# A change to a kernel

A Trainium2 kernel in raw Bass. Each change is traced through the code before it is run; then its result is given, and at the end why.

## The inputs

The reference program's inputs, by name, type and shape:

~~~text
x: float32 [2, 512, 256]
ctx_768: float32 [2, 1024, 192]
L0_attn_w1: float32 [256, 256]
L0_attn_b1: float32 [256]
L0_attn_ww: float32 [496, 256]
L0_attn_bw: float32 [496]
L0_attn_w2: float32 [256, 256]
L0_attn_b2: float32 [256]
L0_attn_gamma: float32 [256]
L0_attn_beta: float32 [256]
L0_xattn_g_x: float32 [256]
L0_xattn_b_x: float32 [256]
L0_xattn_g_c: float32 [192]
L0_xattn_b_c: float32 [192]
L0_xattn_Wq: float32 [256, 1024]
L0_xattn_Wk: float32 [192, 1024]
L0_xattn_Wv: float32 [192, 1024]
L0_xattn_Wo: float32 [1024, 256]
L0_ffn_bn_gamma: float32 [256]
L0_ffn_bn_beta: float32 [256]
L0_ffn_w_q: float32 [2048, 256]
L0_ffn_keys_p: float32 [8, 64, 2, 128]
L0_ffn_down: float32 [16384, 256]
L0_ffn_up: float32 [16384, 256]
L1_attn_w_ln_z: float32 [256, 256]
L1_attn_b_ln_z: float32 [256]
L1_attn_w_dt: float32 [256, 256]
L1_attn_b_dt: float32 [256]
L1_attn_w_y: float32 [256, 256]
L1_attn_b_y: float32 [256]
L1_attn_w_yact: float32 [256, 256]
L1_attn_b_yact: float32 [256]
L1_attn_h0: float32 [256]
L1_attn_w_fc: float32 [1024, 256]
L1_attn_b_fc: float32 [1024]
L1_attn_w_fcact: float32 [1024, 256]
L1_attn_b_fcact: float32 [1024]
L1_attn_w_out: float32 [256, 1024]
L1_attn_b_out: float32 [256]
L1_attn_g_sio: float32 [256]
L1_attn_g_ffn: float32 [256]
L1_xattn_q_w: float32 [256, 256]
L1_xattn_q_b: float32 [256]
L1_xattn_kv_w: float32 [192, 512]
L1_xattn_kv_b: float32 [512]
L1_xattn_proj_w: float32 [256, 256]
L1_xattn_proj_b: float32 [256]
L1_ffn_n1_w: float32 [256]
L1_ffn_n2_w: float32 [256]
L1_ffn_wq: float32 [256, 256]
L1_ffn_wk: float32 [256, 256]
L1_ffn_wv: float32 [256, 256]
L1_ffn_wo: float32 [256, 256]
L1_ffn_qn_w: float32 [16]
L1_ffn_kn_w: float32 [16]
L1_ffn_gate_w: float32 [4, 256]
L1_ffn_e0_up: float32 [512, 256]
L1_ffn_e0_down: float32 [256, 512]
L1_ffn_e1_w1: float32 [512, 256]
L1_ffn_e1_w2: float32 [512, 256]
L1_ffn_e1_down: float32 [256, 512]
L1_ffn_e2_l1: float32 [512, 256]
L1_ffn_e2_l2: float32 [512, 512]
L1_ffn_e2_l3: float32 [512, 512]
L1_ffn_e2_l4: float32 [256, 512]
L1_ffn_e3_down: float32 [256, 256]
L1_ffn_e3_up: float32 [512, 256]
L1_ffn_e3_out: float32 [256, 512]
~~~

## The kernel

This version passes the check below. Parts that the changes do not touch are left out, as marked.

~~~python
from contextlib import ExitStack
import concourse.bass as bass
import numpy as np
from concourse import mybir
from concourse.alu_op_type import AluOpType as ALU
ACT = mybir.ActivationFunctionType
AX = mybir.AxisListType
F32 = mybir.dt.float32
U32 = mybir.dt.uint32
P = 128
BATCH, SEQ, DIM = 2, 512, 256
TOKENS = BATCH * SEQ
TILES = TOKENS // P
SEQ_TILES = SEQ // P
DC = DIM // P
# ... lines 16 to 18 left out
BANK = 512
# ... lines 20 to 23 left out
PICKS = PK_HEADS * TOP
FF, HID, GATES = 1024, 512, 4
MASKED = 64
# ... lines 27 to 29 left out
    def sb(self, name, shape, dtype=F32):
        return self.ctx.enter_context(self.nc.sbuf_tensor(f"{self.stage}_{name}", shape, dtype))
    def sem(self, name):
        return self.nc.alloc_semaphore(f"{self.stage}_{name}")
# ... lines 34 to 36 left out
        self.banks = [tensor[:, n * BANK:(n + 1) * BANK] for n in range(8)]
# ... lines 38 to 52 left out
    def link(self, instruction, scratch=None):
# ... lines 54 to 70 left out
    made = names.sem("ident_steps")
    with nc.Block() as block:
        @block.gpsimd
        def _(pool):
            chain = Chain(pool, made)
            chain.link(pool.memset(ident[:], 0.0))
            chain.link(pool.affine_select(out=ident[:], in_=ident[:], compare_op=ALU.not_equal, fill=1.0,
                                          base=0, pattern=[[-1, P]], channel_multiplier=1))
    return ident
NORM_SEMS = ("steps", "variance_ready", "root_ready", "rows_ready", "turned", "bank_read")
def norm(nc, stage, psum, ident, src, width, eps, centre=True, out_tok=None, out_feat=None,
         kw=P, gain=None, shift=None, loads=None, loaded=None, src_in=None):
    bank = psum.banks
    tiles = src.shape[1]
    chunks = width // kw
# ... lines 86 to 101 left out
                def _(sync):
                    loads(sync)
# ... lines 104 to 150 left out
                def _(pe):
                    for n, (g, c) in enumerate(groups):
                        if n >= 2:
                            bank_read.wait(pe, n - 1)
                        for k in range(per_bank):
                            t = g * per_bank + k
                            rows_ready.wait(pe, t + 1)
                            last = pe.transpose(bank[n % 2][0:kw, k * P:(k + 1) * P],
                                                normed[:, t, c * kw:(c + 1) * kw], ident[:])
                        last.then_inc(turned.semaphore, 1)
# ... lines 161 to 168 left out
    bank = psum.banks
# ... lines 170 to 192 left out
        weights_in = names.sem("weights_in")
# ... lines 194 to 264 left out
            def _(act):
                for n in range(DC * 2):
                    g, c = n // DC, n % DC
                    act.wait_ge(h_turned, n + 1)
                    act.activation(ht[:, c, g * BANK:(g + 1) * BANK], bank[2 + n % 2][:], ACT.Copy).then_inc(ht_ready, 1)
                for t in range(TILES):
                    act.wait_ge(shifted, t + 1)
                    act.activation(logits[:, t % 2], logits[:, t % 2], ACT.Exp).then_inc(exped, 1)
                for n in range(DC * 2):
                    g, c = n // DC, n % DC
                    act.wait_ge(conv_turned, n + 1)
                    act.activation(convt[:, c, g * BANK:(g + 1) * BANK], bank[2 + n % 2][:],
                                   ACT.Copy).then_inc(convt_ready, 1)
# ... lines 278 to 327 left out
            def _(dve):
                steps = Chain(dve, names.sem("residual_steps"))
                for op, row in ((ALU.mult, gamma), (ALU.add, beta)):
                    steps.link(dve.tensor_tensor(conv[:], conv[:], over_tiles(row, TILES), op))
                steps.link(dve.tensor_tensor(x[:], x[:], conv[:], ALU.add))
F32R = mybir.dt.float32r
QUAD = 4
HEAD = DIM // HEADS
# ... lines 336 to 344 left out
        self.first, self.turn, self.per_turn = self.done, turn, per_turn
# ... lines 346 to 356 left out
        self.nc, self.ident, self.psum, self.bank = nc, ident, psum, psum.banks
# ... lines 358 to 482 left out
        before = [None]
# ... lines 484 to 703 left out
            def _(pool):
                self.pool(pool)
            @block.tensor
            def _(pe):
                self.tensor(pe)
            @block.scalar
            def _(act):
                self.scalar(act)
            @block.vector
            def _(dve):
                self.vector(dve)
def project(nc, names, psum, ident, attended, w, w_in, acc, add_from=0, load=None):
    bank = psum.banks
    chunks = w.shape[1]
    turned = names.sb("attended_t", [P, chunks, TOKENS])
    made, taken, projected = (names.sem(f"project_{n}") for n in ("made", "taken", "projected"))
# ... lines 720 to 722 left out
            def _(sync):
                sync.dma_start(w[:], load).then_inc(w_in[0], 16)
# ... lines 725 to 743 left out
        def _(act):
            for n in range(BATCH * chunks):
                g, c = divmod(n, chunks)
                act.wait_ge(made, n + 1)
                act.activation(turned[:, c, g * BANK:(g + 1) * BANK], bank[n % 4], ACT.Copy).then_inc(taken, 1)
        @block.vector
        def _(dve):
            for pair in range(TILES // 2):
                dve.wait_ge(projected, pair + 1)
                rows = acc[:, 2 * pair:2 * pair + 2, add_from:]
                dve.tensor_tensor(rows, rows, by_tile(bank[4 + pair])[:, :, add_from:], ALU.add)
WIDE = 64
class WideAttention(StreamedAttention):
    def __init__(self, nc, names, psum, ident, z, c, v, dram):
        self.nc, self.ident, self.psum, self.bank = nc, ident, psum, psum.banks
        self.z, self.c, self.v, self.dram = z, c, v, dram
# ... lines 760 to 774 left out
        self.values = names.sb("values", [P, 2, self.key_tiles, WIDE])
# ... lines 776 to 785 left out
        self.weights_in = [names.sem(f"weights_{n}_in") for n in range(2)]
# ... lines 787 to 810 left out
        def load(head, slot):
            for kind, name in (("q", "Wq"), ("k", "Wk")):
                sync.dma_start(self.loaded_w[kind][:, slot], self.dram[f"L0_xattn_{name}"][head]).then_inc(
                    self.weights_in[slot], 16)
# ... lines 815 to 820 left out
    def pool(self, pool):
        for n, (dst, value) in enumerate(((self.k_ones[WIDE:, :, :].bitcast(F32), 1.0),
                                          (self.q_low[WIDE:, :, :].bitcast(F32), 0.0), (self.ones[:], 1.0))):
# ... lines 824 to 853 left out
        def pack_values(turn, h):
# ... lines 855 to 858 left out
            rows = self.v[:, b * self.key_tiles:(b + 1) * self.key_tiles, bass.ds(turn * P + h // 2 * WIDE, WIDE)]
            pool.tensor_copy(self.values[:, h % 2], rows).then_inc(self.values_packed, 1)
        def add_probs(turn, h, step):
# ... lines 862 to 867 left out
            if step == 1:
                before = self.probs[:, 0, :]
            else:
                before = self.prob_sums[:]
                pool.wait_ge(self.summed, self.count(turn, h, 0, n_sums, step - 1))
            pool.tensor_tensor(self.prob_sums[:], before, self.probs[:, step, :], ALU.add).then_inc(self.summed, 1)
            if step == self.n_steps - 1:
                pool.wait_ge(self.summed, self.count(turn, h, 0, n_sums, step))
                first, second = self.prob_sums[:, 0:BANK], self.prob_sums[:, BANK:]
# ... lines 877 to 889 left out
    def tensor(self, pe):
        fills = Fills()
        before = [None]
# ... lines 893 to 906 left out
        three = ((0, 0), (0, 1), (1, 0))
        def project(turn, h, kind, n=0):
# ... lines 909 to 912 left out
            def by_feature(x, first, chunks):
                def emit(dst):
                    terms = [(c, i, j) for c in range(chunks) for i, j in three]
# ... lines 916 to 926 left out
        def rows(turn, h):
# ... lines 928 to 939 left out
        def scores(turn, h, tile, piece):
            if not self.exists(turn, h, 2):
                return
            buffer = (h + 2) % QUAD
# ... lines 944 to 965 left out
        def values(turn, h, j):
# ... lines 967 to 969 left out
            buffer = (h + ahead) % 2
# ... lines 971 to 1016 left out
    def scalar(self, act):
        scale = WIDE ** -0.5
        def slot(turn, h):
            buffer = (h + 3) % QUAD
# ... lines 1021 to 1040 left out
    def vector(self, dve):
# ... lines 1042 to 1063 left out
        def low_parts(turn, h, kind, n=0):
            if not self.exists(turn, h, 3):
                return
            buffer = (h + 3) % QUAD
# ... lines 1068 to 1072 left out
            else:
                dve.wait_ge(self.k_high_ready, self.count(turn, h, 3, self.k_fills, n + 1))
                half = self.k_both[WIDE:, buffer, n * BANK:(n + 1) * BANK]
                dve.tensor_tensor(half, self.bank[7][WIDE:, :], half.bitcast(F32), ALU.subtract).then_inc(self.k_taken, 1)
        def unit_outputs(turn, h):
# ... lines 1078 to 1085 left out
            first = b * self.key_tiles
# ... lines 1087 to 1109 left out
            def _(sync):
                self.sync(sync)
            @block.gpsimd
            def _(pool):
                self.pool(pool)
            @block.tensor
            def _(pe):
                self.tensor(pe)
            @block.scalar
            def _(act):
                self.scalar(act)
            @block.vector
            def _(dve):
                self.vector(dve)
def cross_attention(nc, dram, psum, ident, x):
    with ExitStack() as ctx:
# ... lines 1126 to 1132 left out
        with ExitStack() as early:
# ... lines 1134 to 1148 left out
            norm(nc, "cross_norm_x", psum, ident, y, DIM, 1e-5, out_feat=zt, gain=gx, shift=bx,
                 loaded=(affine_in, 64))
            norm(nc, "cross_norm_c", psum, ident, ctx_rows, CTX, 1e-5, out_feat=ct, kw=CK, gain=gc, shift=bc,
                 loaded=(affine_in, 64), src_in=(ctx_in, 16))
# ... lines 1153 to 1155 left out
                def _(act):
                    act.wait_ge(wv_in, 16)
                    for parts, src, k in halves:
                        act.activation(parts[0][:, k, :], src[:, k, :], ACT.Copy).then_inc(high_ready, 1)
                @block.vector
                def _(dve):
                    for n, (parts, src, k) in enumerate(halves):
                        dve.wait_ge(high_ready, n + 1)
                        dve.tensor_tensor(parts[1][:, k, :], src[:, k, :], parts[0][:, k, :].bitcast(F32), ALU.subtract)
# ... lines 1165 to 1169 left out
        project(nc, names, psum, ident, attended, wo, (wo_in, 16), x, load=dram["L0_xattn_Wo"])
def all_values(nc, names, psum, c, v, parts):
    bank = psum.banks
    made = names.sem("values_made")
    taken = {0: names.sem("taken_act"), 1: names.sem("taken_dve")}
    fills = [(t, half) for t in range(CTX_TILES) for half in range(HEADS * WIDE // BANK)]
    with nc.Block() as block:
        @block.tensor
        def _(pe):
            for n, (t, half) in enumerate(fills):
                if n >= 4:
                    pe.wait_ge(taken[n % 2], (n - 4) // 2 + 1)
                terms = [(k, i, j) for k in range(2) for i, j in ((0, 0), (0, 1), (1, 0))]
                for m, (k, i, j) in enumerate(terms):
                    last = pe.matmul(bank[n % 4], c[i][:, k, t * P:(t + 1) * P],
                                     parts[j][:, k, half * BANK:(half + 1) * BANK],
                                     start=m == 0, stop=m == len(terms) - 1)
                last.then_inc(made, 1)
        @block.scalar
        def _(act):
            for n, (t, half) in enumerate(fills):
                if n % 2 == 0:
                    act.wait_ge(made, n + 1)
                    act.activation(v[:, t, half * BANK:(half + 1) * BANK], bank[n % 4], ACT.Copy).then_inc(taken[0], 1)
        @block.vector
        def _(dve):
            for n, (t, half) in enumerate(fills):
                if n % 2:
                    dve.wait_ge(made, n + 1)
                    dve.tensor_copy(v[:, t, half * BANK:(half + 1) * BANK], bank[n % 4]).then_inc(taken[1], 1)
def product_key_experts(nc, dram, psum, ident, x):
    bank = psum.banks
    sides = 2 * PK_HEADS
    slots = EXPERTS // P
    cols = 16
    blocks = P // 2 // cols
    with ExitStack() as ctx:
# ... lines 1207 to 1212 left out
        made, gelued = names.sem("made"), names.sem("gelued")
# ... lines 1214 to 1216 left out
        with ExitStack() as early:
# ... lines 1218 to 1220 left out
            with ExitStack() as earliest:
                first = Names(nc, earliest, "picks_first")
# ... lines 1223 to 1249 left out
        with nc.Block() as block:
            @block.tensor
            def _(pe):
                def weights(tile):
# ... lines 1254 to 1289 left out
            def _(act):
                act.wait_ge(summed, SEQ_TILES)
                for m in range(slots):
                    act.wait_ge(made, slots + m + 1)
                    act.activation(gates[:, m, :], bank[4 + m % 4], ACT.Gelu).then_inc(gelued, 1)
            @block.gpsimd
            def _(pool):
                pool.iota(row_numbers[:], pattern=[[1, P]], base=0, channel_multiplier=0,
                          allow_small_or_imprecise_dtypes=True).then_inc(numbered, 1)
                for side in range(2):
                    pool.wait_ge(numbered, side + 1)
                    pool.iota(col_numbers[side * P // 2:(side + 1) * P // 2, :], pattern=[[1, 2 * slots]],
                              base=-side * slots, channel_multiplier=0,
                              allow_small_or_imprecise_dtypes=True).then_inc(numbered, 1)
                with pool.Fori(0, TILES) as tile:
                    for u in range(deep):
                        pool.wait_ge(rows_compared, tile * deep + u + 1)
                        weight = chosen[:, tile, 2, u * cols:(u + 1) * cols].unsqueeze(2).to_broadcast([P, cols, P])
                        pool.tensor_tensor(rows_hot[:, u], rows_hot[:, u], weight, ALU.mult).then_inc(rows_ready, 1)
            @block.vector
            def _(dve):
# ... lines 1311 to 1315 left out
                first, second = chosen[:, 0:TILES, 0, :], chosen[:, 0:TILES, 1, :]
# ... lines 1317 to 1330 left out
                with dve.Fori(0, BATCH) as b:
# ... lines 1332 to 1342 left out
                    for tile in range(SEQ_TILES):
                        dve.wait_ge(summed, b * SEQ_TILES + tile + 1)
                        rows = x[:, bass.ds(b * SEQ_TILES + tile, 1), :].rearrange("p t d -> p (t d)")
# ... lines 1346 to 1359 left out
        def _(pool):
            pool.iota(iota_side[:], pattern=[[1, PK_KEYS]], base=0, channel_multiplier=0,
                      allow_small_or_imprecise_dtypes=True)
        @block.tensor
        def _(pe):
            pe.wait_ge(wq_in, 16)
            pe.wait_ge(keys_in, 16)
            for c in range(DC):
                for side in range(sides):
                    n, k = divmod(c * sides + side, 8)
                    last = pe.matmul(bank[n][:, k * PK_KEYS:(k + 1) * PK_KEYS], wq[:, side, c * P:(c + 1) * P],
                                     keys[:, side, :], start=True, stop=True)
                    if k == 7:
                        last.then_inc(fused_made, 1)
        @block.scalar
        def _(act):
            act.wait_ge(spread_ready, 1)
            act.activation(root[:], spread[:], ACT.Sqrt).then_inc(root_ready, 1)
            for n in range(DC * sides // 8):
                c, part = divmod(n, sides // 8)
                act.wait_ge(fused_made, n + 1)
                act.activation(fused[:, c, part * BANK:(part + 1) * BANK], bank[n], ACT.Copy)
# ... lines 1382 to 1400 left out
def pick(nc, names, psum, ident, xnt, fused, chosen, iota_side, yt, down, gates, down_in, made, gelued):
    bank = psum.banks
# ... lines 1403 to 1406 left out
    which = names.sb("which", [P, 2, sides, TOP], U32)
# ... lines 1408 to 1414 left out
    found = names.sb("found", [P, 2, 3, 2, PICKS])
    scores_made, scores_ready, best_ready = names.sem("scores_made"), names.sem("scores_ready"), names.sem("best_ready")
    found_ready, turned, taken = names.sem("found_ready"), names.sem("turned"), names.sem("taken")
# ... lines 1418 to 1546 left out
def gated_scan(nc, dram, psum, ident, x):
    bank = psum.banks
    with ExitStack() as ctx:
# ... lines 1550 to 1559 left out
        with ExitStack() as early:
            inner = Names(nc, early, "scan_early")
            kinds = ("ln_z", "dt", "yact", "y")
# ... lines 1563 to 1572 left out
            made, acted, negated = inner.sem("made"), inner.sem("acted"), inner.sem("negated")
# ... lines 1574 to 1587 left out
            norm(nc, "scan_rms", psum, ident, y, DIM, 1e-6, centre=False, out_feat=xnt, gain=gains[:, 0],
                 loaded=(gains_in, 16))
            spots = [(m, b) for m in range(DC) for b in range(BATCH)]
            with nc.Block() as block:
# ... lines 1592 to 1618 left out
                def _(act):
# ... lines 1620 to 1626 left out
                    for m, b in spots:
# ... lines 1628 to 1630 left out
                        act.activation(keep[:, m, b * BANK:(b + 1) * BANK], bank[n % 4], ACT.Sigmoid,
                                       bias=minus_dt[:, m:m + 1], scale=-1.0).then_inc(acted, 1)
                        n += 1
                    for m, b in spots:
                        act.wait_ge(made, n + 1)
                        act.activation(act_y[:, m, b * BANK:(b + 1) * BANK], bank[n % 4], ACT.Silu,
                                       bias=bias["yact"][:, m:m + 1]).then_inc(acted, 1)
                        n += 1
                @block.vector
                def _(dve):
                    chain = Chain(dve, dve_steps)
                    dve.wait_ge(square_in, 16 * 9)
                    dve.tensor_scalar(minus_dt[:], bias["dt"][:], -1.0, None, ALU.mult).then_inc(negated, 1)
                    for n, (m, b) in enumerate(spots):
                        part = slice(b * BANK, (b + 1) * BANK)
                        dve.wait_ge(acted, 4 + n + 1)
                        chain.link(dve.tensor_tensor(open_z[:, m, part], open_z[:, m, part], open_dt[:, m, part], ALU.mult))
                        dve.tensor_tensor_scan(h[:, m, part], keep[:, m, part], open_z[:, m, part], h0[:, m:m + 1],
                                               ALU.mult, ALU.add).then_inc(scanned, 1)
                    for n, (m, b) in enumerate(spots):
                        part = slice(b * BANK, (b + 1) * BANK)
                        dve.wait_ge(acted, 8 + n + 1)
                        dve.wait_ge(y_made, n + 1)
                        dve.scalar_tensor_tensor(out=gated[:, m, part], in0=bank[4 + n], scalar=bias["y"][:, m:m + 1],
                                                 in1=act_y[:, m, part], op0=ALU.add, op1=ALU.mult).then_inc(gated_ready, 1)
                    for pair in range(TILES // 2):
                        both = slice(2 * pair, 2 * pair + 2)
                        dve.wait_ge(turned, pair + 1)
                        dve.tensor_tensor(y[:, both, :], y[:, both, :], by_tile(bank[pair]), ALU.add).then_inc(added, 1)
        norm(nc, "scan_rms_ff", psum, ident, y, DIM, 1e-6, centre=False, out_feat=xnt, gain=gains[:, 1],
             loaded=(gains_in, 16))
        hidden = names.sb("hidden", [P, FF // P, TOKENS])
        act_h = names.sb("act_h", [P, 2, BANK])
        made_act, acted = names.sem("ff_made_act"), names.sem("ff_acted")
        made, multiplied, out_made, stored = (names.sem(n) for n in ("ff_made", "ff_multiplied", "ff_out_made", "ff_stored"))
        steps = names.sem("ff_steps")
        jobs = [(b, f) for b in range(BATCH) for f in range(FF // P)]
        with nc.Block() as block:
            @block.tensor
            def _(pe):
                pe.wait_ge(ff_in, 16 * 5)
                for n, (b, f) in enumerate(jobs):
                    part = slice(b * BANK, (b + 1) * BANK)
                    if n >= 2:
                        pe.wait_ge(acted, n - 1)
# ... lines 1676 to 1684 left out
                    last.then_inc(made, 1)
                pe.wait_ge(multiplied, len(jobs))
# ... lines 1687 to 1694 left out
            def _(act):
                act.wait_ge(ff_in, 16 * 5)
                for n, (b, f) in enumerate(jobs):
                    act.wait_ge(made_act, n + 1)
                    if n >= 2:
                        act.wait_ge(multiplied, n - 1)
                    act.activation(act_h[:, n % 2, :], bank[n % 2], ACT.Silu, bias=b_ff[:, 1, f:f + 1]).then_inc(acted, 1)
            @block.vector
            def _(dve):
# ... lines 1704 to 1707 left out
                for n, (b, f) in enumerate(jobs):
                    dve.wait_ge(acted, n + 1)
                    dve.wait_ge(made, n + 1)
                    dve.scalar_tensor_tensor(out=hidden[:, f, b * BANK:(b + 1) * BANK], in0=bank[2 + n % 2],
                                             scalar=b_ff[:, 0, f:f + 1], in1=act_h[:, n % 2, :], op0=ALU.add,
                                             op1=ALU.mult).then_inc(multiplied, 1)
                for pair in range(TILES // 2):
                    both = slice(2 * pair, 2 * pair + 2)
                    dve.wait_ge(out_made, pair + 1)
                    dve.tensor_tensor(x[:, both, :], x[:, both, :], by_tile(bank[4 + pair]), ALU.add).then_inc(stored, 1)
def small_cross_attention(nc, dram, psum, ident, x):
    bank = psum.banks
    with ExitStack() as ctx:
# ... lines 1721 to 1726 left out
        with ExitStack() as early:
# ... lines 1728 to 1733 left out
            loaded = inner.sem("loaded")
# ... lines 1735 to 1737 left out
            def loads(sync):
                for dst, name in ((ct, "ctx_t"), (wkv, "L1_xattn_kv_w"), (wq, "L1_xattn_q_w")):
                    sync.dma_start(dst[:], dram[name]).then_inc(loaded, 16)
# ... lines 1741 to 1744 left out
            with nc.Block() as block:
                @block.tensor
                def _(pe):
                    pe.wait_ge(loaded, 16 * 6)
# ... lines 1749 to 1762 left out
                def _(dve):
                    dve.wait_ge(loaded, 16 * 6)
                    for t in range(CTX_TILES):
                        dve.wait_ge(kv_made, t + 1)
                        dve.tensor_tensor(kv[:, t, :], bank[t % 4], bkv[:], ALU.add).then_inc(kv_ready, 1)
                    for pair in range(TILES // 2):
                        dve.wait_ge(q_made, pair + 1)
                        dve.tensor_tensor(q[:, 2 * pair:2 * pair + 2, :], by_tile(bank[4 + pair]), over_tiles(bq, 2),
                                          ALU.add).then_inc(q_ready, 1)
# ... lines 1772 to 1778 left out
                def _(act):
                    for t in range(CTX_TILES):
                        act.wait_ge(kv_ready, t + 1)
                        act.activation(kh[:, t, :], kv[:, t, 0:DIM], ACT.Copy).then_inc(k_high, 1)
                    for pair in range(TILES // 2):
                        some = slice(2 * pair, 2 * pair + 2)
                        act.wait_ge(q_ready, pair + 1)
                        act.activation(qh[:, some, :], q[:, some, :], ACT.Copy, scale=HEAD ** -0.5).then_inc(q_high, 1)
                @block.gpsimd
                def _(pool):
                    for t in range(CTX_TILES):
                        pool.wait_ge(k_high, t + 1)
                        pool.tensor_tensor(kl[:, t, :], kv[:, t, 0:DIM], kh[:, t, :].bitcast(F32), ALU.subtract)
# ... lines 1792 to 1795 left out
def last_block(nc, dram, psum, ident, x):
    with ExitStack() as ctx:
# ... lines 1798 to 1801 left out
        with ExitStack() as early:
# ... lines 1803 to 1812 left out
            project(nc, inner, psum, ident, [attended[:, t, :] for t in range(TILES)], wo,
                    (wo_in, 16), y, add_from=MASKED)
        mixture(nc, dram, psum, ident, x, y, gains, gains_in)
def normed_heads(nc, dram, psum, ident, x, y, qkv, high, low, gains, gains_in, wo, wo_in):
    bank = psum.banks
    with ExitStack() as ctx:
        names = Names(nc, ctx, "heads_early")
        ht = names.sb("ht", [P, DC, TOKENS])
# ... lines 1821 to 1826 left out
        loaded = names.sem("loaded")
        made, taken, power_ready, root_ready, steps, rows_ready, high_ready = (
            names.sem(n) for n in ("made", "taken", "power_ready", "root_ready", "steps", "rows_ready", "high_ready"))
        def loads(sync):
            sync.dma_start(gains[:], dram["L1_ffn_gains"]).then_inc(gains_in, 16)
            sync.dma_start(w[:], dram["L1_ffn_wqkv"]).then_inc(loaded, 16)
            load_row(sync, head_gain[:], dram["L1_ffn_head_gain"], loaded)
            sync.dma_start(wo[:], dram["L1_ffn_wo"]).then_inc(wo_in, 16)
        norm(nc, "last_norm", psum, ident, x, DIM, 1e-5, out_tok=y, loads=loads)
        norm(nc, "last_rms", psum, ident, y, DIM, 1.1920929e-07, centre=False, out_feat=ht, gain=gains[:, 0],
             loaded=(gains_in, 16))
        with nc.Block() as block:
            @block.tensor
            def _(pe):
                pe.wait_ge(loaded, 32)
                for t in range(TILES):
                    qk, v = bank[2 * (t % 4)], bank[2 * (t % 4) + 1]
                    if t >= 4:
                        pe.wait_ge(taken, t - 3)
                    for dst, cols in ((qk, slice(0, 2 * DIM)), (v[:, 0:DIM], slice(2 * DIM, 3 * DIM))):
                        for c in range(DC):
                            last = pe.matmul(dst, ht[:, c, t * P:(t + 1) * P], w[:, c, cols], start=c == 0,
                                             stop=c == DC - 1)
                    last.then_inc(made, 1)
            @block.scalar
            def _(act):
                for t in range(TILES):
                    act.wait_ge(made, t + 1)
                    act.activation(qkv[:, t, :], psum.all[:, 2 * (t % 4) * BANK:2 * (t % 4) * BANK + 3 * DIM],
                                   ACT.Copy).then_inc(taken, 1)
                act.wait_ge(power_ready, 1)
                act.activation(root[:], power[:], ACT.Sqrt).then_inc(root_ready, 1)
                for t in range(TILES):
                    act.wait_ge(rows_ready, t + 1)
                    act.activation(high[:, t, 0:DIM], qkv[:, t, 0:DIM], ACT.Copy, scale=HEAD ** -0.5)
                    act.activation(high[:, t, DIM:], qkv[:, t, DIM:2 * DIM], ACT.Copy).then_inc(high_ready, 1)
            @block.gpsimd
            def _(pool):
                for t in range(TILES):
                    pool.wait_ge(high_ready, t + 1)
                    pool.tensor_tensor(low[:, t, DIM:], qkv[:, t, DIM:2 * DIM], high[:, t, DIM:].bitcast(F32), ALU.subtract)
            @block.vector
            def _(dve):
                chain = Chain(dve, steps)
                for t in range(TILES):
                    dve.wait_ge(taken, t + 1)
                    last = dve.tensor_tensor(squares[:, t, :], qkv[:, t, 0:2 * DIM], qkv[:, t, 0:2 * DIM], ALU.mult)
                chain.link(last)
                chain.link(dve.tensor_reduce(power[:], squares[:].rearrange("p t (h r) -> p t h r", r=HEAD), AX.X, ALU.add))
                dve.tensor_scalar(power[:], power[:], 1.0 / HEAD, 1.1920929e-07, ALU.mult, ALU.add).then_inc(power_ready, 1)
                dve.wait_ge(root_ready, 1)
                dve.wait_ge(loaded, 32)
                chain.link(dve.reciprocal(inverse[:], root[:]))
                for t in range(TILES):
                    rows = qkv[:, t, 0:2 * DIM].rearrange("p (h r) -> p h r", r=HEAD)
                    last = dve.tensor_tensor(rows, rows, inverse[:, t, :].unsqueeze(2).to_broadcast([P, 2 * HEADS, HEAD]),
                                             ALU.mult)
                chain.link(last)
                for t in range(TILES):
                    rows = qkv[:, t, 0:2 * DIM].rearrange("p (s h r) -> p s h r", s=2, r=HEAD)
                    gain = head_gain[:].rearrange("p (s r) -> p s r", s=2).unsqueeze(2).to_broadcast([P, 2, HEADS, HEAD])
                    dve.tensor_tensor(rows, rows, gain, ALU.mult).then_inc(rows_ready, 1)
                for t in range(TILES):
                    dve.wait_ge(high_ready, t + 1)
                    dve.scalar_tensor_tensor(out=low[:, t, 0:DIM], in0=qkv[:, t, 0:DIM], scalar=HEAD ** -0.5,
                                             in1=high[:, t, 0:DIM].bitcast(F32), op0=ALU.mult, op1=ALU.subtract)
def mixture(nc, dram, psum, ident, x, y, gains, gains_in):
    bank = psum.banks
    with ExitStack() as ctx:
        names = Names(nc, ctx, "mix")
        xt = names.sb("xt", [P, DC, TOKENS])
# ... lines 1898 to 1936 stand in the diff
        probs = names.sb("probs", [P, TILES, 8])
        best = names.sb("best", [P, TILES, 8])
        which = names.sb("which", [P, TILES, 8], U32)
        which_f = names.sb("which_f", [P, TILES, 2])
        share = names.sb("share", [P, TILES, 2])
        hit = names.sb("hit", [P, 2, TILES, GATES])
        weights = names.sb("weights", [P, TILES, GATES])
# ... lines 1944 to 1955 stand in the diff
                for t in range(TILES):
                    for c in range(DC):
# ... lines 1958 to 1999 stand in the diff
                chain.link(dve.tensor_reduce(top[:], logits[:], AX.X, ALU.max))
                dve.tensor_tensor(logits[:], logits[:], top[:].unsqueeze(2).to_broadcast([P, TILES, GATES]),
                                  ALU.subtract).then_inc(shifted, 1)
                chain.link(dve.memset(probs[:], -1.0))
                dve.wait_ge(exped, 1)
                chain.link(dve.tensor_reduce(total[:], logits[:], AX.X, ALU.add))
                chain.link(dve.reciprocal(total[:], total[:]))
                chain.link(dve.tensor_tensor(probs[:, :, 0:GATES], logits[:],
                                             total[:].unsqueeze(2).to_broadcast([P, TILES, GATES]), ALU.mult))
                for t in range(TILES):
                    last = dve.max(best[:, t, :], probs[:, t, :])
                chain.link(last)
                for t in range(TILES):
                    last = dve.max_index(which[:, t, :], best[:, t, :], probs[:, t, :])
                chain.link(last)
                dve.tensor_copy(which_f[:], which[:, :, 0:2])
                chain.link(dve.tensor_tensor(total[:], best[:, :, 0], best[:, :, 1], ALU.add))
                chain.link(dve.tensor_scalar(total[:], total[:], 1e-8, None, ALU.add))
                chain.link(dve.reciprocal(total[:], total[:]))
                chain.link(dve.tensor_tensor(share[:], best[:, :, 0:2], total[:].unsqueeze(2).to_broadcast([P, TILES, 2]),
                                             ALU.mult))
                dve.wait_ge(numbered, 1)
                for k in range(2):
                    both = [P, TILES, GATES]
                    chain.link(dve.tensor_tensor(hit[:, k], which_f[:, :, k:k + 1].to_broadcast(both),
# ... lines 2025 to 2047 stand in the diff
def build(nc, dram, out):
    with ExitStack() as ctx:
        names = Names(nc, ctx, "all")
        psum = Psum(ctx.enter_context(nc.psum_tensor("psum", [P, 8 * BANK], F32)))
        for name in NORM_SEMS:
            psum.norm_sems[name] = Counted(names.sem(f"norm_{name}"))
        x = names.sb("x", [P, TILES, DIM])
        x_in, stored = names.sem("x_in"), names.sem("stored")
        x_rows = dram["x"].rearrange("(t p) d -> p t d", p=P)
        with nc.Block() as block:
            @block.sync
            def _(sync):
                sync.dma_start(x[:], x_rows).then_inc(x_in, 16)
            @block.vector
            def _(dve):
                dve.wait_ge(x_in, 16)
        ident = constants(nc, names)
        for n, stage in enumerate(STAGES):
            if START <= n < STOP:
                before = nc.snapshot_sems()
                stage(nc, dram, psum, ident, x)
                nc.clear_and_free_semaphores(nc.allocated_since(before))
# ... lines 2070 to 2072 left out
            def _(sync):
                sync.dma_start(out.rearrange("(t p) d -> p t d", p=P), x[:]).then_inc(stored, 16)
                sync.wait_ge(stored, 16)
# ... lines 2076 to 2082 left out
def layouts(a):
    out = {"x": a["x"].reshape(TOKENS, DIM)}
# ... lines 2085 to 2088 left out
    out["ctx"] = a["ctx_768"].reshape(BATCH * KEYS, CTX)
# ... lines 2090 to 2120 left out
    out["L1_ffn_wqkv"] = np.concatenate([_turned(a[f"L1_ffn_{name}"]) for name in ("wq", "wk", "wv")], axis=2)
    out["L1_ffn_head_gain"] = np.concatenate([a["L1_ffn_qn_w"], a["L1_ffn_kn_w"]])
    out["L1_ffn_wo"] = _turned(a["L1_ffn_wo"])
    for name in ("gate_w", "e0_up", "e0_down", "e1_w1", "e1_w2", "e1_down", "e2_l1", "e2_l2", "e2_l3", "e2_l4",
                 "e3_down", "e3_up", "e3_out"):
        out[f"L1_ffn_{name}"] = _turned(a[f"L1_ffn_{name}"])
# ... lines 2127 to 2131 left out
    arrays, dram = {}, {}
# ... lines 2133 to 2135 left out
        dram[name] = nc.dram_tensor(f"in_{name}", a.shape, mybir.dt.from_np(a.dtype), kind="ExternalInput").ap()
# ... lines 2137 to 2140 left out
~~~

## The check

Each version is built for the chip and then run in the instruction-level simulator with its race detector on. The run must end, and the outputs must be finite and agree with the reference within bounds. A version can fail by a data race, a semaphore race, a deadlock, NaN or inf, wrong values, a read of memory that it has not written, or a refusal by the build. The simulator fills memory that was never written with NaN and refuses most reads of bytes that still belong to an earlier tile.

## Change 1, to the kernel above

~~~diff
--- before.py
+++ after.py
@@ -1898,39 +1898,51 @@
         shapes = {"e0_up": (DIM, HID), "e0_down": (HID, DIM), "e1_w1": (DIM, HID), "e1_w2": (DIM, HID),
                   "e1_down": (HID, DIM), "e2_l1": (DIM, HID), "e2_l2": (HID, HID), "e2_l3": (HID, HID),
                   "e2_l4": (HID, DIM), "e3_down": (DIM, DIM), "e3_up": (DIM, HID), "e3_out": (HID, DIM)}
-        w = {k: names.sb(f"w_{k}", [P, rows // P, cols]) for k, (rows, cols) in shapes.items()}
+        x_parts = names.sb("x_parts", [P, 2, DC, TOKENS], F32R)
+        hidden = [names.sb(f"hidden{n}", [P, 2, HID // P, BANK], F32R) for n in range(3)]
+        narrow = names.sb("narrow", [P, 2, DIM // P, BANK], F32R)
+        layers = [(("e1_w1", "e1_w2"), x_parts, hidden[0], ("silu", "times")), (("e2_l1",), x_parts, hidden[1], ("gelu",)),
+                  (("e3_down",), x_parts, narrow, ("gelu",)), (("e2_l2",), hidden[1], hidden[2], ("gelu",)),
+                  (("e1_down",), hidden[0], 1, ("out",)), (("e2_l3",), hidden[2], hidden[1], ("gelu",)),
+                  (("e3_up",), narrow, hidden[0], ("gelu",)), (("e0_up",), x_parts, hidden[2], ("gelu",)),
+                  (("e2_l4",), hidden[1], 2, ("out",)), (("e3_out",), hidden[0], 3, ("out",)),
+                  (("e0_down",), hidden[2], 0, ("out",))]
+        uses, jobs = [], []
+        for batch in range(BATCH):
+            for ws, src, dst, kinds in layers:
+                for m in range(shapes[ws[0]][1] // P):
+                    for k, kind in enumerate(kinds):
+                        jobs.append((len(uses) + k, src, dst, kind, batch, m))
+                uses += ws
+        banks, acted_deep, loaded_deep, parts_deep = 6, 4, 4, 3
+        act_jobs = [n for n, job in enumerate(jobs) if job[3] in ("silu", "gelu")]
+        dve_jobs = [n for n, job in enumerate(jobs) if job[3] != "silu"]
+        last_of = {job[0]: n for n, job in enumerate(jobs)}
+        def acted_count(n):
+            return sum(j <= n for j in act_jobs)
+        def taken_count(n):
+            return sum(j <= n for j in dve_jobs)
+        def silu_or_self(n):
+            return n + 1 if jobs[n][3] == "silu" else n
+        def writer(buffer, before):
+            return max((j for j in range(before) if jobs[j][2] is buffer), default=None)
+        size = max(rows // P * cols for rows, cols in shapes.values())
+        loaded = names.sb("loaded", [P, loaded_deep, size])
+        w_parts = names.sb("w_parts", [P, parts_deep, 2, size], F32R)
+        acted = names.sb("acted", [P, acted_deep, BANK])
         gate = names.sb("gate", [P, DC, GATES])
-        gate_in, weights_in = names.sem("gate_in"), names.sem("weights_in")
+        gate_in = names.sem("gate_in")
+        weights_in = [names.sem(f"weights_{n}_in") for n in range(loaded_deep)]
+        def load(sync, u):
+            rows, cols = shapes[uses[u]]
+            sync.dma_start(loaded[:, u % loaded_deep, 0:rows // P * cols].rearrange("p (c n) -> p c n", n=cols),
+                           dram[f"L1_ffn_{uses[u]}"]).then_inc(weights_in[u % loaded_deep], 16)
         def loads(sync):
             sync.dma_start(gate[:], dram["L1_ffn_gate_w"]).then_inc(gate_in, 16)
-            for k in shapes:
-                sync.dma_start(w[k][:], dram[f"L1_ffn_{k}"]).then_inc(weights_in, 16)
+            for u in range(loaded_deep):
+                load(sync, u)
         norm(nc, "mix_rms", psum, ident, y, DIM, 1.1920929e-07, centre=False, out_feat=xt, gain=gains[:, 1],
              loaded=(gains_in, 16), loads=loads)
-        act0 = names.sb("act0", [P, HID // P, TOKENS])
-        act1 = names.sb("act1", [P, HID // P, TOKENS])
-        act2 = names.sb("act2", [P, HID // P, TOKENS])
-        act2b = names.sb("act2b", [P, HID // P, TOKENS])
-        act3 = names.sb("act3", [P, DIM // P, TOKENS])
-        layers = [("e1_w1", xt, act1, "silu"), ("e1_w2", xt, act1, "times"), ("e2_l1", xt, act2, "gelu"),
-                  ("e0_up", xt, act0, "gelu"), ("e3_down", xt, act3, "gelu"), ("e2_l2", act2, act2b, "gelu"),
-                  ("e0_down", act0, 0, "out"), ("e2_l3", act2b, act2, "gelu"), ("e3_up", act3, act0, "gelu"),
-                  ("e1_down", act1, 1, "out"), ("e2_l4", act2, 2, "out"), ("e3_out", act0, 3, "out")]
-        jobs = []
-        for name, src, dst, kind in layers:
-            for part in range(BATCH):
-                for m in range(shapes[name][1] // P):
-                    jobs.append((name, src, dst, kind, part, m))
-        engine_of = ["dve" if job[3] in ("times", "out") else "act" for job in jobs]
-        place = []
-        for n in range(len(jobs)):
-            place.append(sum(e == engine_of[n] for e in engine_of[:n + 1]))
-        def writer(buffer, part, before):
-            found = [n for n in range(before) if jobs[n][2] is buffer and jobs[n][4] == part]
-            return found[-1] if found else None
-        def reader(buffer, part, before):
-            found = [n for n in range(before) if jobs[n][1] is buffer and jobs[n][4] == part]
-            return found[-1] if found else None
         logits = names.sb("logits", [P, TILES, GATES])
         top = names.sb("top", [P, TILES])
         total = names.sb("total", [P, TILES])
@@ -1944,12 +1956,29 @@
         numbers = names.sb("numbers", [P, GATES])
         gate_made, shifted, exped, steps = (names.sem(n) for n in ("gate_made", "shifted", "exped", "steps"))
         numbered, made = names.sem("numbered"), names.sem("made")
-        taken = {"act": names.sem("taken_act"), "dve": names.sem("taken_dve")}
+        x_high, x_ready = names.sem("x_high"), names.sem("x_ready")
+        w_high, w_ready = names.sem("w_high"), names.sem("w_ready")
+        acted_ready, taken = names.sem("acted_ready"), names.sem("taken")
+        product, product_high = names.sem("product"), names.sem("product_high")
         with nc.Block() as block:
+            @block.sync
+            def _(sync):
+                for u in range(loaded_deep, len(uses)):
+                    sync.wait_ge(w_ready, u - loaded_deep + 1)
+                    load(sync, u)
             @block.gpsimd
             def _(pool):
                 pool.iota(numbers[:], pattern=[[1, GATES]], base=0, channel_multiplier=0,
                           allow_small_or_imprecise_dtypes=True).then_inc(numbered, 1)
+                for u, name in enumerate(uses):
+                    n = shapes[name][0] // P * shapes[name][1]
+                    src, dst = loaded[:, u % loaded_deep, 0:n], w_parts[:, u % parts_deep, :, 0:n]
+                    pool.wait_ge(weights_in[u % loaded_deep], 16 * (u // loaded_deep + 1))
+                    if u >= parts_deep:
+                        pool.wait_ge(made, last_of[u - parts_deep] + 1)
+                    pool.tensor_copy(dst[:, 0], src).then_inc(w_high, 1)
+                    pool.wait_ge(w_high, u + 1)
+                    pool.tensor_tensor(dst[:, 1], src, dst[:, 0].bitcast(F32), ALU.subtract).then_inc(w_ready, 1)
             @block.tensor
             def _(pe):
                 pe.wait_ge(gate_in, 16)
@@ -1958,42 +1987,62 @@
                         last = pe.matmul(bank[7][:, t * GATES:(t + 1) * GATES], xt[:, c, t * P:(t + 1) * P], gate[:, c, :],
                                          start=c == 0, stop=c == DC - 1)
                 last.then_inc(gate_made, 1)
-                pe.wait_ge(weights_in, 16 * len(shapes))
-                for n, (name, src, dst, kind, part, m) in enumerate(jobs):
-                    if n >= 4:
-                        pe.wait_ge(taken[engine_of[n - 4]], place[n - 4])
-                    source = writer(src, part, n)
-                    if source is not None:
-                        pe.wait_ge(taken[engine_of[source]], place[source])
-                    chunks = shapes[name][0] // P
-                    if kind == "out":
-                        for k in range(2):
-                            t = part * SEQ_TILES + 2 * m + k
-                            for c in range(chunks):
-                                last = pe.matmul(bank[n % 4][:, k * DIM:(k + 1) * DIM], src[:, c, t * P:(t + 1) * P],
-                                                 w[name][:, c, :], start=c == 0, stop=c == chunks - 1)
+                three = ((0, 0), (0, 1), (1, 0))
+                for n, (u, src, dst, kind, batch, m) in enumerate(jobs):
+                    if n >= banks:
+                        before = n - banks
+                        if jobs[before][3] == "silu":
+                            pe.wait_ge(acted_ready, acted_count(before))
+                        else:
+                            pe.wait_ge(taken, taken_count(before))
+                    pe.wait_ge(w_ready, u + 1)
+                    if src is x_parts:
+                        pe.wait_ge(x_ready, batch + 1)
                     else:
-                        for c in range(chunks):
-                            last = pe.matmul(bank[n % 4], w[name][:, c, m * P:(m + 1) * P],
-                                             src[:, c, part * BANK:(part + 1) * BANK], start=c == 0, stop=c == chunks - 1)
+                        pe.wait_ge(taken, taken_count(writer(src, n)))
+                    rows, cols = shapes[uses[u]]
+                    chunks = rows // P
+                    w = w_parts[:, u % parts_deep, :, 0:chunks * cols].rearrange("p a (c n) -> p a c n", n=cols)
+                    first = batch * BANK if src is x_parts else 0
+                    terms = [(c, i, j) for c in range(chunks) for i, j in three]
+                    for k in range(2 if kind == "out" else 1):
+                        for e, (c, i, j) in enumerate(terms):
+                            if kind == "out":
+                                t = 2 * m + k
+                                last = pe.matmul(bank[n % banks][:, k * DIM:(k + 1) * DIM],
+                                                 src[:, i, c, t * P:(t + 1) * P], w[:, j, c, :],
+                                                 start=e == 0, stop=e == len(terms) - 1)
+                            else:
+                                last = pe.matmul(bank[n % banks], w[:, i, c, m * P:(m + 1) * P],
+                                                 src[:, j, c, first:first + BANK],
+                                                 start=e == 0, stop=e == len(terms) - 1)
                     last.then_inc(made, 1)
             @block.scalar
             def _(act):
+                for batch in range(BATCH):
+                    cols = slice(batch * BANK, (batch + 1) * BANK)
+                    act.activation(x_parts[:, 0, :, cols], xt[:, :, cols], ACT.Copy).then_inc(x_high, 1)
                 act.wait_ge(shifted, 1)
                 act.activation(logits[:], logits[:], ACT.Exp).then_inc(exped, 1)
-                for n, (name, src, dst, kind, part, m) in enumerate(jobs):
-                    if engine_of[n] != "act":
-                        continue
+                for k, n in enumerate(act_jobs):
+                    _, _, dst, kind, _, m = jobs[n]
                     act.wait_ge(made, n + 1)
-                    used = reader(dst, part, n)
-                    if used is not None and m == 0:
-                        act.wait_ge(made, max(used, n) + 1)
-                    act.activation(dst[:, m, part * BANK:(part + 1) * BANK], bank[n % 4],
-                                   ACT.Silu if kind == "silu" else ACT.Gelu).then_inc(taken["act"], 1)
+                    if k >= acted_deep:
+                        act.wait_ge(taken, taken_count(silu_or_self(act_jobs[k - acted_deep])))
+                    last = act.activation(acted[:, k % acted_deep, :], bank[n % banks],
+                                          ACT.Silu if kind == "silu" else ACT.Gelu)
+                    if kind == "gelu":
+                        last = act.activation(dst[:, 0, m, :], bank[n % banks], ACT.Gelu)
+                    last.then_inc(acted_ready, 1)
             @block.vector
             def _(dve):
                 chain = Chain(dve, steps)
                 big = 3.4028234663852886e38
+                for batch in range(BATCH):
+                    cols = slice(batch * BANK, (batch + 1) * BANK)
+                    dve.wait_ge(x_high, batch + 1)
+                    dve.tensor_tensor(x_parts[:, 1, :, cols], xt[:, :, cols], x_parts[:, 0, :, cols].bitcast(F32),
+                                      ALU.subtract).then_inc(x_ready, 1)
                 dve.wait_ge(gate_made, 1)
                 chain.link(dve.tensor_scalar(logits[:], bank[7][:, 0:TILES * GATES].rearrange("p (t e) -> p t e", e=GATES),
                                              big, -big, ALU.min, ALU.max))
@@ -2025,23 +2074,32 @@
                                                  numbers[:].unsqueeze(1).to_broadcast(both), ALU.is_equal))
                     chain.link(dve.tensor_tensor(hit[:, k], hit[:, k], share[:, :, k:k + 1].to_broadcast(both), ALU.mult))
                 chain.link(dve.tensor_tensor(weights[:], hit[:, 0], hit[:, 1], ALU.add))
-                for n, (name, src, dst, kind, part, m) in enumerate(jobs):
-                    if engine_of[n] != "dve":
+                products = 0
+                for n in dve_jobs:
+                    _, _, dst, kind, batch, m = jobs[n]
+                    dve.wait_ge(made, n + 1)
+                    if kind == "out":
+                        before = [j for j in range(n) if jobs[j][3:] == ("out", batch, m)]
+                        if before:
+                            dve.wait_ge(taken, taken_count(before[-1]))
+                        for k in range(2):
+                            t = batch * SEQ_TILES + 2 * m + k
+                            last = dve.scalar_tensor_tensor(
+                                out=y[:, t, MASKED:], in0=bank[n % banks][:, k * DIM + MASKED:(k + 1) * DIM],
+                                scalar=weights[:, t, dst:dst + 1], in1=y[:, t, MASKED:], op0=ALU.mult, op1=ALU.add)
+                        last.then_inc(taken, 1)
                         continue
-                    dve.wait_ge(made, n + 1)
+                    values = acted[:, (acted_count(n) - 1) % acted_deep, :]
+                    dve.wait_ge(acted_ready, acted_count(n))
                     if kind == "times":
-                        source = writer(dst, part, n - m)
-                        dve.wait_ge(taken["act"], place[source])
-                        half = dst[:, m, part * BANK:(part + 1) * BANK]
-                        last = dve.tensor_tensor(half, half, bank[n % 4], ALU.mult)
-                    else:
-                        for k in range(2):
-                            t = part * SEQ_TILES + 2 * m + k
-                            last = dve.scalar_tensor_tensor(
-                                out=y[:, t, MASKED:], in0=bank[n % 4][:, k * DIM + MASKED:(k + 1) * DIM],
-                                scalar=weights[:, t, dst:dst + 1], in1=y[:, t, MASKED:], op0=ALU.mult, op1=ALU.add)
-                    last.then_inc(taken["dve"], 1)
-                dve.wait_ge(taken["dve"], place[-1])
+                        products += 1
+                        dve.tensor_tensor(values, values, bank[n % banks], ALU.mult).then_inc(product, 1)
+                        dve.wait_ge(product, products)
+                        dve.tensor_copy(dst[:, 0, m, :], values).then_inc(product_high, 1)
+                        dve.wait_ge(product_high, products)
+                    dve.tensor_tensor(dst[:, 1, m, :], values, dst[:, 0, m, :].bitcast(F32), ALU.subtract
+                                      ).then_inc(taken, 1)
+                dve.wait_ge(taken, len(dve_jobs))
                 dve.tensor_tensor(x[:], x[:], y[:], ALU.add)
 STAGES = [dynamic_conv, cross_attention, product_key_experts, gated_scan, small_cross_attention, last_block]
 START, STOP = 0, 99
~~~

### Trace

1. Hunks in order.
   - Hunk 1 replaces the resident weights `w` and the act buffers with `x_parts`, three `hidden`, `narrow`, `loaded` (4 slots), `w_parts` (3 slots) and `acted` (4 slots). It makes one `weights_in` semaphore per slot and rebuilds `layers`, `jobs` and the helper counts.
   - Hunk 2 swaps the semaphores, adds a sync loader and adds the Pool split of weights.
   - Hunk 3 rewrites the PE loop to six banks and three F32R terms, the ACT loop, and the DVE split of `x_parts`.
   - Hunk 4 rewrites the DVE job loop and the last wait.

2. Job table. Per batch: w1/w2 interleaved are jobs 0–7 (u 0, 1); l1 8–11 (u2); e3_down 12–13 (u3); l2 14–17 (u4); e1_down 18–19 (u5); l3 20–23 (u6); e3_up 24–27 (u7); e0_up 28–31 (u8); l4 32–33 (u9); e3_out 34–35 (u10); e0_down 36–37 (u11). That gives 38 jobs and 12 uses a batch, so 76 and 24. Each tuple has six fields, and `jobs[j][3:]` is (kind, batch, m). An "out" layer has 256/128 = 2 values of m, and `2 * m + k` covers the four tiles of a batch.

3. Weight loading. Slots 0–3 are loaded by `loads` inside the norm. For u=4 sync waits `w_ready >= 1`, given by Pool's subtract for u=0, and that followed `wait_ge(w_high, 1)`. So both Pool reads of slot 0 have ended. Pool then waits `weights_in[0] >= 32`. Could two DMAs fill one count? The second on a slot is issued only after Pool passed the first wait, so each semaphore has one DMA in flight. Last trip: u=23 waits `w_ready >= 20`, and Pool waits `weights_in[3] >= 96`, six loads on that slot. The counts agree.

4. `w_parts` reuse. u=3 overwrites slot 0 after `made >= last_of[0] + 1` = 7, meaning job 6 is complete; the PE page says matmuls complete in program order. Could Pool block PE? Job 12 is the first to need u=3, and job 6 comes earlier. Middle: u=12 waits for use 9, whose last job is 33, while job 38 needs u=12. Use 13 waits `last_of[10]` = 35, again earlier than its own first job, 39. There is no cycle. The high part is read by the subtract only after `wait_ge(w_high, u + 1)`, which supplies the wait that Pool needs.

5. Banks. Job n uses bank n%6; gate scores stay in bank 7. Job 6 (bank 0) waits `acted_ready >= 1`, the silu reading of job 0. Job 7 waits `taken >= 1`, and job 1 is "times", whose only bank reader is DVE. Job 14 waits for job 8: `taken_count(8)` = 5 (1, 3, 5, 7, 8). DVE's `taken` for a gelu follows `acted_ready`, placed on the second of two ACT reads in a strict FIFO queue, so both bank reads precede it. Job 75 waits for 69 (e0_up, m=3) in the same way. No bank has a PE writer beside a reader.

6. `acted` slots. ACT's k=0..3 are jobs 0, 2, 4, 6; k=4 is job 8 and waits `taken_count(silu_or_self(0))` = `taken_count(1)` = 1. DVE at job 1 takes slot `(1-1)%4` = 0, and at job 8 slot `(5-1)%4` = 0. These match. Does job 1's in-place product get read too early? `product` is waited before the copy, and `product_high` before the subtract, so DVE's own pipeline hazard is covered there.

7. Source readiness. Job 14 reads `hidden[1]`: its writer is 11, `taken_count(11)` = 8. DVE signals after writing the low half, and the high half was ACT's, seen through `acted_ready`. Job 18 waits for writer 7 (count 4), 20 for 17, 24 for 13, 32 for 23, 34 for 27, 36 for 31. In batch 1, job 52 waits for writer 49. The latest write is chosen each time. `x_parts` halves arrive through `x_high` then `x_ready`, with batch+1.

8. Overwriting hidden buffers, since the explicit `reader` wait has been removed. Job 20 rewrites `hidden[1]`, read by 14–17; ACT waits `made >= 21`, so those are complete. Job 24 rewrites `hidden[0]` (readers 18–19), 28 rewrites `hidden[2]` (readers 20–23), 39 `hidden[0]` (readers 34–35), 46 `hidden[1]` (readers 32–33), 50 `narrow` (readers 24–27), 52 `hidden[2]` (readers 36–37). Each readers' job precedes the writer's `made`. Could ACT's new high half overtake DVE's old subtract? PE waited on `taken` of the old writer before reading, so that subtract ended earlier.

9. Progress. PE runs jobs 0–6 while DVE is still routing; 7 waits for DVE. DVE routing needs `gate_made` and `exped`; ACT gives `exped` before its job loop, and the x split on ACT waits for nothing. DVE, ACT and PE all walk jobs in rising order with waits pointing backwards. DVE's own wait for `before[-1]` concerns an earlier job in its list. No cycle appears.

10. The y accumulation. Each "out" waits for the preceding "out" of the same batch and m, for example 32 on 18, so the read of `y` is fresh. The last wait is `taken >= 68` (34 per batch), and the last job is an "out", so the final add sees all of `y`.

11. Values. Terms (0,0), (0,1), (1,0) pair high and low on both operand orders; start and stop mark the first and last of each group. In "out", groups k=0 and k=1 share a bank with disjoint columns, and the first is finished before the second's start clears bits, so nothing is lost. Dropping low×low costs little.

12. Operands. Pool touches SBUF only. The subtracts take the high part as F32 by bitcast, as printed elsewhere. Moving sizes are 512 and 256, within a bank.

13. Space. `xt` 8192, `x_parts` 16384, hidden 49152, `narrow` 8192, `loaded` 32768, `w_parts` 49152 and `acted` 8192 make 172032 bytes; `x`, `y` and `ident` bring 188928. The Trainium skill's figure is about 208 KiB, leaving about 23,900 for the norm's scratch and small tiles. The norm's allocations are left out; two row-wide tiles of 8192 would fit, three would not, so the total cannot be formed.

14. Weighing. No race, unwritten read, cycle or wrong count was found. The riskiest new access is ACT's overwrite of a hidden buffer without a reader wait, closed by `act.wait_ge(made, n + 1)` with PE in order. Remaining doubt is SBUF space during the norm. The forecast is a pass.

Verdict before the run: it passes the check (chance of passing: 83 in 100).

### Result

The version passed the check.

## Why change 1 passed

A near version failed with a data race:

~~~text
RaceCondition: Single-core race (core 0)
READ(last_y) without proper synchronization with prior op WRITE(last_y) which is DVE instruction #2640, but this READ is only synchronized with DVE instructions through #2636.
Prior Instruction I-13175 : DVE TensorScalarPtr wait:S[mix_made]>=33 out=[dt.float32@last_y_set+64:[[2048, 128], [1, 192]]] in=[dt.float32@psum_set+1088:[[4096, 128], [1, 192]], dt.float32@mix_weights_set+2:[[32, 128], [1, 1]], dt.float32@last_y_set+64:[[2048, 128], [1, 192]]] op0=AluOpType.mult reverse0=False op1=AluOpType.add reverse1=False apply_transpose=False is_tensor_scalar_addr=False is_scalar_tensor_tensor=True is_tensor_tensor_scan=False negate_second_output=False 
[cut]
~~~

From that version to this one:

~~~diff
--- before.py
+++ after.py
@@ -2080,4 +2080,7 @@
                     dve.wait_ge(made, n + 1)
                     if kind == "out":
+                        before = [j for j in range(n) if jobs[j][3:] == ("out", batch, m)]
+                        if before:
+                            dve.wait_ge(taken, taken_count(before[-1]))
                         for k in range(2):
                             t = batch * SEQ_TILES + 2 * m + k
~~~

Two "out" jobs of one batch and m read and rewrite the same `y` rows on DVE. The line that orders them is `dve.wait_ge(taken, taken_count(before[-1]))`.

The near version lacks it. Its named write is job 32 (e2_l4, m=0, k=0): `S[mix_made]>=33`, weights offset 2, and PSUM offset 1088 = bank 2 plus 64. The message cuts off the reader; it is likely job 34 (e3_out, m=0). With the line gone, job 34's ordering comes through PE: bank 4 was last used by job 28, so PE waits `taken_count(28)`, and `made` carries only that far. Job 28's subtract, those of 29 to 31 and then job 32's first write are DVE instructions 2636 to 2640, matching "through #2636". Job 18 needed no such help: PE reuses its bank at job 24, whose `made` DVE waits for before job 32.

In this version job 34 waits for job 32's `taken`. The deciding rule is the message's, that an earlier DVE write needs a synchronised count. The Trainium skill's Vector engine page says likewise that DRAIN does not make a same-engine read-after-write safe. It also records one intervening DVE op removing the stale read; three lie between these two, so harm on a chip is not shown.

The trace in hindsight. The forecast was right. Step 10 decided it: it describes the wait that step 9 quotes as `before[-1]`, and names the pair 32 on 18. In batch 0 the pairs that truly depend on the line are 34 on 32 and 36 on 34, and likewise for m=1, since PE's waits before those jobs reach no DVE work after job 31; 18 to 32 is also ordered through PE's bank wait. Step 14 ranked the overwrite of the hidden buffers as riskiest; that access is closed as step 8 says, through PE and `made`. Recounted: 76 jobs, 24 uses, 34 `taken` a batch, `taken_count(8)` = 5, `taken_count(11)` = 8, 172032 bytes, about 23,900 left. Step 13 rested on left-out norm allocations; the pass settles that the space suffices.

To carry over. When jobs on DVE accumulate into the same rows, check that a wait on the previous update's count or a later DVE one, or an explicit drain, orders each after it; a wait borrowed through the PSUM bank rotation reaches back only as far as the job that last held the bank.
